# A change to a kernel

A Trainium2 kernel in raw Bass. Each change is traced through the code before it is run; then its result is given, and at the end why.

## The inputs

From the reference program:

~~~python
kernel_name = 'mk_early_fusion_d1_tok_img1024_r4_8b0485'
~~~

The reference program's inputs, by name, type and shape:

~~~text
x: float32 [4, 512, 256, 4]
txt: float32 [4, 512, 256]
L0_tok_weight: float32 [256, 4]
L0_tok_weighted_sum: float32 [256, 256]
L0_attn_Wq: float32 [256, 1024]
L0_attn_Wk: float32 [256, 1024]
L0_attn_Wv: float32 [256, 1024]
L0_attn_Wg: float32 [256, 1024]
L0_attn_bg: float32 [1024]
L0_attn_Wo: float32 [1024, 256]
L0_ffn_wqkv: float32 [2, 256, 1536]
L0_ffn_q_scale: float32 [2, 64]
L0_ffn_k_scale: float32 [2, 64]
L0_ffn_wo: float32 [2, 512, 256]
L0_ffn_ln_g: float32 [2, 256]
L0_ffn_ln_b: float32 [2, 256]
L0_ffn_w1: float32 [2, 256, 1364]
L0_ffn_b1: float32 [2, 1364]
L0_ffn_w2: float32 [2, 682, 256]
L0_ffn_b2: float32 [2, 256]
~~~

## The kernel

This version passes the check below. Parts that the changes do not touch are left out, as marked.

~~~python
import concourse.bass as bass
from concourse import mybir
from contextlib import ExitStack
F32 = mybir.dt.float32
F32R = mybir.dt.float32r
BF16 = mybir.dt.bfloat16
I32 = mybir.dt.int32
ALU = mybir.AluOpType
ACT = mybir.ActivationFunctionType
AX = mybir.AxisListType
P = 128
B, N, D = 4, 1024, 256
NIMG = 512
DP = 4
TB = N // P
T = B * TB
KC = D // P
HEADS, DH = 16, 64
INNER = HEADS * DH
PAIRS = HEADS // 2
LH = 8
LINNER = LH * DH
# ... lines 23 to 37 left out
class Memory:
# ... lines 39 to 46 left out
        self.norm = self.wa + 81920
        self.tail = self.norm + 384
        self.end = nc.sbuf_usable_end
    def place(self, at, end, *wanted):
        out = []
        for name, shape, dt in wanted:
            size = 2 if dt == BF16 else 4
            for n in shape[1:]:
                size *= n
            out.append(self.nc.alloc_sbuf_tensor_at(name, shape, dt, offset=at))
            at += (size + 31) // 32 * 32
            assert at <= end, (name, at, end)
        return out, at
# ... lines 60 to 63 left out
        self.sem, self.credit = sem, credit
    def after(self, n):
        return self.sem, self.credit + n
# ... lines 67 to 70 left out
        self.eng, self.sem, self.base, self.n = eng, sem, 0, 0
# ... lines 72 to 87 left out
    for _ in range(count):
        nc.tensor.transpose(K.ps[:, bank, 0:P], K.ident[:], K.ident[:])
def rsqrt(nc, chain, out, tmp, val, steps=3):
    chain(nc.vector.tensor_scalar(out.bitcast(I32), val.bitcast(I32), -0.5, RSQRT_SEED, ALU.mult, ALU.add))
    for _ in range(steps):
        newton(nc, chain, out, tmp, val)
def newton(nc, chain, out, tmp, val):
    chain(nc.vector.tensor_tensor(tmp, out, out, ALU.mult))
    chain(nc.vector.scalar_tensor_tensor(tmp, tmp, -0.5, val, ALU.mult, ALU.mult))
    chain(nc.vector.scalar_tensor_tensor(out, tmp, 1.5, out, ALU.add, ALU.mult))
class Stats:
    def __init__(self, st, n, groups, mean, rstd, tmp, dev):
        self.st, self.n, self.groups, self.mean, self.rstd, self.tmp, self.dev = st, n, groups, mean, rstd, tmp, dev
# ... lines 101 to 103 left out
    def variance(self, nc, chain):
        n, g = self.n, self.groups
# ... lines 106 to 108 left out
        chain(nc.vector.tensor_scalar(mean, rstd, 1.0 / g, None, ALU.mult))
        chain(nc.vector.tensor_tensor(dev, v[:, :, :, 1], mean.unsqueeze(2).to_broadcast([P, n, g]), ALU.subtract))
        chain(nc.vector.tensor_tensor(dev, dev, dev, ALU.mult))
        chain(nc.vector.tensor_reduce(tmp, dev, AX.X, ALU.add))
        chain(nc.vector.tensor_reduce(rstd, v[:, :, :, 2], AX.X, ALU.add))
        chain(nc.vector.tensor_scalar(rstd, rstd, 1.0 / D, LN_EPS, ALU.mult, ALU.add))
        chain(nc.vector.scalar_tensor_tensor(dev[:, :, 0], tmp, 1.0 / g, rstd, ALU.mult, ALU.add))
    def deviation(self, nc, chain):
        rsqrt(nc, chain, self.rstd, self.tmp, self.dev[:, :, 0])
def tok_phase(nc, s, mem, K, A):
    ps = K.ps
# ... lines 120 to 122 left out
    (xin, xth), _ = mem.place(mem.x, mem.const, ("tok_x", [P, SLOTS, NC, P], F32), ("tok_xT_hi", [P, SLOTS, NC, P], F32R))
    base = K.attn_base
    (wh, wl), at = mem.place(
        mem.tail + 8192, mem.end, ("tok_w_hi", [P, NC, D], F32R), ("tok_w_lo", [P, NC, D], F32R))
    assert at <= K.attn_xn_at
    (warm,), _ = mem.place(K.attn_xn_at + 2048, mem.end, ("tok_warm", [P, D], BF16))
    (wraw, ws, wrow, xtl), _ = mem.place(
# ... lines 130 to 134 left out
    with nc.Block() as block:
        @block.sync
        def _(sp):
# ... lines 138 to 141 left out
            def weight(k):
                raw, source = K.attn_raw[k]
                for r, c in zip(raw, source):
# ... lines 145 to 163 left out
            for n in range(SLOTS, JT * B):
# ... lines 165 to 179 left out
            sp.wait_ge(*s.kept_in.after(16 * (B - 1 + 1)))
# ... lines 181 to 184 left out
        def _(act):
            def w_hi(d):
                act.wait_ge(*s.tok_wraw.after(d + 1))
                w = slice(d * KC, (d + 1) * KC)
# ... lines 189 to 204 left out
            for n in range(JT * B):
                if n + 2 < JT * B:
# ... lines 207 to 210 left out
                if n == JT * B - 3:
                    act.wait_ge(*s.tok_lo.after(JT * B - 2))
                    act.wait_ge(*s.tok_mm.after(JT * B - 3))
# ... lines 214 to 223 left out
        def _(dve):
            chain = Chain(dve, s.tok_dve.sem)
            norm = K.attn_norm
            def w_raw(d):
# ... lines 228 to 230 left out
                wide = wrow[:, d:d + 1, :].to_broadcast([P, KC, D])
                nc.vector.tensor_tensor(wraw[:, d * KC:(d + 1) * KC, :], ws[:], wide, ALU.mult).then_inc(s.tok_wraw.sem, 1)
            def w_lo(d):
                dve.wait_ge(*s.tok_whi.after(d + 1))
                w = slice(d * KC, (d + 1) * KC)
# ... lines 236 to 240 left out
            def first_norm(j):
                if j >= FIRST:
                    dve.wait_ge(*a.attn_t_done.after(j - FIRST + 1))
                nc.vector.tensor_scalar(xn[:, j % 2, 0:P], K.H[:, j, 0:P], norm.mean[:, j:j + 1], norm.rstd[:, j:j + 1],
                                        ALU.subtract, ALU.mult)
                nc.vector.tensor_scalar(xn[:, j % 2, P + 1:D], K.H[:, j, P + 1:D], norm.mean[:, j:j + 1],
                                        norm.rstd[:, j:j + 1], ALU.subtract, ALU.mult).then_inc(a.attn_xn.sem, 1)
            def first_low(j):
                dve.wait_ge(*a.attn_t_hi.after(j + 1))
                if j == 0:
                    dve.wait_ge(*s.tok_mm.after(JT * B - 1))
                    dve.wait_ge(*s.tok_lo.after(JT * B))
                nc.vector.tensor_tensor(xnl[:, j], xn[:, j], f32(xnh[:, j]), ALU.subtract)
                cols = slice(j * P, (j + 1) * P)
                nc.vector.tensor_tensor(xt_lo[:, :, cols], ps[:, 6 + j, 0:D].rearrange("p (c t) -> p c t", c=KC),
                                        f32(xt_hi[:, :, cols]), ALU.subtract).then_inc(a.attn_t_done.sem, 1)
# ... lines 257 to 268 left out
            for n in range(2, JT * B):
                x_lo(n)
                if n in (5, 6, 7, 8):
                    first = 2 * (n - 5)
                    if n == 7:
                        dve.wait_ge(*s.txt_in.after(32))
                    elif n < 7:
                        dve.wait_ge(*s.tok_h.after(first + 2))
                    for j in (first, first + 1):
                        last = nc.vector.bn_stats(norm.st[:, j, :], K.H[:, j, :])
                if n == 8:
                    chain(last)
                if n == 9:
                    norm.variance(nc, chain)
                if n == 11:
                    norm.deviation(nc, chain)
# ... lines 285 to 302 left out
        def _(pe):
# ... lines 304 to 315 left out
            for n in range(JT * B):
                if n == JT * B - 2:
# ... lines 318 to 325 left out
def attention_phase(nc, s, mem, K, A):
    ps = K.ps
    H = K.H
    wh, wl, wv = K.attn_wh, K.attn_wl, K.attn_wv
    woh, wol, woraw = K.attn_woh, K.attn_wol, K.attn_woraw
    KEY, Q, GATE = range(3)
    OC = DH + 1
# ... lines 333 to 338 stand in the diff
        ("attn_tanh", [P, 2, INNER], F32), ("attn_out", [P, 2, INNER], F32))
    gt = og[:]
    (kl, kh), at = mem.place(
# ... lines 342 to 357 stand in the diff
    def xt_fill(b, j):
        return j if isinstance(b, int) and b == 0 else fills(b - 1, False)[0](j // 2 + 1, 6 + j % 2)
    def xt_high(b, j):
        return j if isinstance(b, int) and b == 0 else fills(b - 1, False)[1](j // 2 + 1, 4 + j % 2)
    def batches(eng, batch):
        for b in range(B):
            batch(b, b == 0, b == B - 1)
    with nc.Block() as block:
        @block.sync
        def _(sp):
# ... lines 368 to 370 left out
            sp.wait_ge(*s.attn_g_mm.after(TB * B))
# ... lines 372 to 377 left out
        def _(pool):
            nc.gpsimd.tensor_copy(wv[:, 1, :, DH:OC], K.ident[:, 0:1].unsqueeze(1).to_broadcast([P, 2 * PAIRS, 1])
                                  ).then_inc(s.attn_set.sem, 1)
        @block.scalar
        def _(act):
# ... lines 383 to 390 left out
            def exp_(n, at):
                act.wait_ge(*s.attn_a_full.after(n + 1))
                act.wait_ge(*s.attn_feat.room(n, 2))
                nc.scalar.activation(ex[:, at % 2], ps[:, at % 2], ACT.Exp).then_inc(s.attn_exp.sem, 1)
            def key_high(b, j):
                for half in range(2):
                    act.wait_ge(*s.attn_feat.after(AB * b + 2 * j + half + 1))
# ... lines 398 to 404 stand in the diff
                                         ACT.Tanh, scale=0.5).then_inc(s.attn_b_done.sem, 1)
            def ot_hi(b, last, u, which):
                t_fill = fills(b, last)[0]
                for half in range(2):
                    k = 3 * which + half
                    act.wait_ge(*s.attn_t_full.after(t_fill(u, k) + 1))
                    nc.scalar.activation(oth[:, 4 * half:4 * half + 4, :].rearrange("p c t -> p (c t)"),
                                         ps[:, 6 + k % 2], ACT.Copy).then_inc(s.attn_t_hi.sem, 1)
            def take_g(b):
                act.wait_ge(*s.attn_g_mm.after(TB * b + TB))
                for half in range(2):
                    for c in range(KC):
                        nc.scalar.activation(gt[:, c, half * HALF:(half + 1) * HALF], ps[:, 2 + 2 * c + half],
                                             ACT.Copy).then_inc(s.attn_gt.sem, 1)
            def batch(b, first, last):
                for j in range(TB):
                    for half in range(2):
                        exp_(AB * b + 2 * j + half, half)
                    if first and j + 2 < TB:
                        x_high(b, j + 2)
                    if not first and j == 0:
                        ot_hi(b - 1, False, STAGES, 0)
                    key_high(b, j)
                    if not first and j == 1:
                        ot_hi(b - 1, False, STAGES, 1)
                    if not first and j in (2, 3):
                        x_high(b, j + 4)
                    if first and j in (2, 3):
                        K.high_part(act, s, 3, j - 2)
                    if first and j == 5:
                        nc.scalar.activation(woh[:], woraw[:], ACT.Copy).then_inc(s.attn_wo_hi.sem, 1)
                exp_(AB * b + 16, 0)
                take_g(b)
                for u in range(STAGES):
                    for f in range(0 if u else 1, 2):
                        exp_(AB * b + 16 + 4 * u + f, f)
                    if u:
                        ot_hi(b, last, u, 0)
                    for f in range(2, 4):
                        exp_(AB * b + 16 + 4 * u + f, f)
# ... lines 445 to 458 left out
            t_full, t_hi = (f(STAGES, 0) for f in fills(B - 1, True))
            for k in range(4):
                act.wait_ge(*s.attn_t_full.after(t_full + k + 1))
                nc.scalar.activation((oth, oth2)[k // 2][:, k % 2 * 4:k % 2 * 4 + 4, :].rearrange("p c t -> p (c t)"),
                                     ps[:, 6 + k % 2], ACT.Copy).then_inc(s.attn_t_hi.sem, 1)
        @block.vector
        def _(dve):
            chain = Chain(dve, s.attn_dve.sem)
            def normalise(b, j):
# ... lines 468 to 470 left out
                nc.vector.tensor_scalar(xn[:, j % 2, 0:P], H[:, tile, 0:P], mean[:, j:j + 1], rs[:, j:j + 1],
                                        ALU.subtract, ALU.mult)
                nc.vector.tensor_scalar(xn[:, j % 2, P + 1:D], H[:, tile, P + 1:D], mean[:, j:j + 1], rs[:, j:j + 1],
                                        ALU.subtract, ALU.mult).then_inc(s.attn_xn.sem, 1)
            def next_tile(b, j):
                return TB * b + j if isinstance(b, int) else bass.ds(TB * b + j, 1)
            def low(b, j):
                dve.wait_ge(*s.attn_t_hi.after(xt_high(b, j) + 1))
                nc.vector.tensor_tensor(xnl[:, j], xn[:, j % 2], f32(xnh[:, j]), ALU.subtract)
                cols = slice(j * P, (j + 1) * P)
                nc.vector.tensor_tensor(xtl[:, :, cols], ps[:, 6 + j % 2, 0:D].rearrange("p (c t) -> p c t", c=KC),
                                        f32(xth[:, :, cols]), ALU.subtract).then_inc(s.attn_t_done.sem, 1)
            def feature(n, at, dst):
                dve.wait_ge(*s.attn_exp.after(n + 1))
                chain(nc.vector.tensor_scalar(ex[:, at % 2], ex[:, at % 2], 1.0, None, ALU.min))
                src, e = ps[:, at % 2], ex[:, at % 2]
# ... lines 487 to 489 left out
            def key_features(b, j):
                wait(dve, s.attn_g_mm, TB * b + j - 1)
                for half in range(2):
                    feature(AB * b + 2 * j + half, half, kraw[:, j % 2, half * HALF:(half + 1) * HALF])
            def key_low(b, j):
                for half in range(2):
                    cols = slice(half * HALF, (half + 1) * HALF)
                    dve.wait_ge(*s.attn_khi.after(2 * TB * b + 2 * j + half + 1))
                    nc.vector.tensor_tensor(kl[:, j % 2, cols], kraw[:, j % 2, cols], f32(kh[:, j % 2, cols]),
                                            ALU.subtract).then_inc(s.attn_klo.sem, 1)
            def ot_lo(b, last, u, which):
                t_hi = fills(b, last)[1]
                for half in range(2):
                    dve.wait_ge(*s.attn_t_hi.after(t_hi(u, 2 * which + half) + 1))
                    m = slice(4 * half, 4 * half + 4)
                    nc.vector.tensor_tensor(otl[:, m, :].rearrange("p c t -> p (c t)"), ps[:, 6 + (3 * which + half) % 2],
                                            f32(oth[:, m, :].rearrange("p c t -> p (c t)")),
                                            ALU.subtract).then_inc(s.attn_t_done.sem, 1)
            def residual(b, last, u, which):
                dve.wait_ge(*s.attn_t_full.after(fills(b, last)[0](u, 3 * which + 2) + 1))
                tile = H[:, bass.ds(TB * b + 2 * u - 2 + which, 1), :]
                nc.vector.tensor_tensor(tile, ps[:, 6 + which % 2:7 + which % 2, 0:D], tile,
                                        ALU.add).then_inc(s.attn_t_done.sem, 1)
            def h_stats(b, last, u):
                dve.wait_ge(*s.attn_t_done.after(fills(b, last)[0](u, 5) + 1))
# ... lines 515 to 535 stand in the diff
                for g in range(2):
                    done = nc.vector.tensor_copy(kv[:, g * PG:(g + 1) * PG, :],
                                                 ps[:, 4 + g, 0:PG * OC].rearrange("p (m c) -> p m c", c=OC))
                done.then_inc(s.attn_kv.sem, 1)
            EARLY = TB * (B - 1)
            early = K.tile_stats(0, EARLY)
            def query_feature(b, u, f):
                feature(AB * b + 16 + 4 * u + f, f, qt[:, 2 * f:2 * f + 2, :])
            def batch(b, first, last):
                for j in range(TB):
                    key_features(b, j)
                    if first:
                        if j + 2 < TB:
                            low(b, j + 2)
                        if j + 3 < TB:
# ... lines 551 to 557 stand in the diff
                    if first and j >= TB - 2:
                        K.low_part(dve, nc.vector, s, 3, j - TB + 2)
                    if not first and j == 1:
                        ot_lo(b - 1, False, STAGES, 1)
                        normalise(b, 6)
                        normalise(b, 7)
                    if not first and j in (1, 2):
                        h_stats(b - 1, False, STAGES - 2 + j)
                    if not first and j in (2, 3):
                        low(b, j + 4)
                    if not last:
                        done = nc.vector.bn_stats(st[:, j, :], H[:, next_tile(b + 1, j), :])
                if not last:
                    chain(done)
                query_feature(b, 0, 0)
                query_feature(b, 0, 1)
                early.variance(nc, chain) if last else norm.variance(nc, chain)
                if first:
# ... lines 576 to 578 left out
                query_feature(b, 0, 2)
                query_feature(b, 0, 3)
                if last:
                    early.deviation(nc, chain)
                    chain(nc.vector.scalar_tensor_tensor(K.l_shift[:, 0:EARLY], K.l_mean[:, 0:EARLY], -1.0,
                                                         K.l_rstd[:, 0:EARLY], ALU.mult, ALU.mult))
# ... lines 585 to 599 stand in the diff
                    if not last:
                        for w in range(2):
                            normalise(b + 1, 2 * u - 2 + w)
                    elif u == 1:
                        dve.wait_ge(*K.local_s[0].const_in.after(16 * len(K.tables(0) + K.signs)))
                        for k in range(3):
                            done = K.scale_table(k)
                        chain(done)
                    else:
                        for k in range(2 * u - 4, 2 * u - 2):
                            dve.wait_ge(*K.local_s[0].w_hi.after(k + 1))
                            nc.vector.tensor_tensor(K.local_l[:, K.quarters[k]], K.local_raw[:, K.quarters[k]],
                                                    f32(K.local_h[:, K.quarters[k]]), ALU.subtract)
# ... lines 613 to 620 stand in the diff
                            low(b + 1, 2 * u - 2 + w)
            batches(dve, batch)
            t_full, t_hi = (f(STAGES, 0) for f in fills(B - 1, True))
            def last_lo(which):
                for k in (2 * which, 2 * which + 1):
                    dve.wait_ge(*s.attn_t_hi.after(t_hi + k + 1))
                    m = slice(k % 2 * 4, k % 2 * 4 + 4)
                    hi, lo = (v[:, m, :].rearrange("p c t -> p (c t)") for v in ((oth, otl), (oth2, otl2))[which])
                    nc.vector.tensor_tensor(lo, ps[:, 6 + k % 2], f32(hi), ALU.subtract).then_inc(s.attn_t_done.sem, 1)
            def last_residual(which):
# ... lines 631 to 637 stand in the diff
            for which in range(2):
                last_residual(which)
            dve.wait_ge(*s.attn_t_done.after(t_full + 6))
            for w in range(2):
                nc.vector.bn_stats(K.h_stats[:, T - 2 + w], H[:, T - 2 + w])
        @block.tensor
        def _(pe):
# ... lines 645 to 652 left out
            def rows(w, tile, bank0, full, free, count, halves=(0, 1)):
                for half in halves:
                    cols = slice(half * HALF, (half + 1) * HALF)
                    pe.wait_ge(*free.room(count + half, 2))
                    for c in range(KC):
                        t = slice(tile * P, (tile + 1) * P)
                        last = matmul3(nc, ps[:, bank0 + half], xth[:, c, t], xtl[:, c, t],
                                       wh[:, w, c, cols], wl[:, w, c, cols], c == 0, c == KC - 1)
                    last.then_inc(full.sem, 1)
            def keys(b, j):
                pe.wait_ge(*s.attn_t_done.after(xt_fill(b, j) + 1))
                rows(KEY, j, 0, s.attn_a_full, s.attn_feat, AB * b + 2 * j)
            def gates(b, n, halves=(0, 1)):
                rows(GATE, n, 2, s.attn_b_full, s.attn_b_done, GB * b + 2 * n, halves)
            def g_products(b, j):
                pe.wait_ge(*s.attn_klo.after(2 * TB * b + 2 * j + 2))
                if j == 0:
                    pe.wait_ge(*s.attn_b_done.after(GB * b))
                    pe.wait_ge(*s.attn_o.after(OB * b))
                for c in range(KC):
                    x = slice(c * P, (c + 1) * P)
                    for half in range(2):
                        cols = slice(half * HALF, (half + 1) * HALF)
                        last = matmul3(nc, ps[:, 2 + 2 * c + half], xnh[:, j, x], xnl[:, j, x],
                                       kh[:, j % 2, cols], kl[:, j % 2, cols], j == 0, j == TB - 1)
                last.then_inc(s.attn_g_mm.sem, 1)
            def kv_products(b):
                for g in range(2):
                    pe.wait_ge(*s.attn_gt.after(4 * b + 2 * g + 2))
                    for m in range(g * PG, (g + 1) * PG):
                        for c in range(KC):
                            for e in range(2):
                                h = 2 * m + e
                                last = nc.tensor.matmul(ps[e * DH:(e + 1) * DH, 4 + g, m % PG * OC:(m % PG + 1) * OC],
# ... lines 687 to 689 left out
            def queries(b, u, f):
                n = AB * b + 16 + 4 * u + f
                pe.wait_ge(*s.attn_feat.room(n, 2))
                for i in range(2):
                    m = 2 * f + i
                    for c in range(KC):
                        t = slice(2 * u * P, (2 * u + 2) * P)
                        last = matmul3(nc, ps[:, f % 2, i * 2 * P:(i + 1) * 2 * P], wh[:, Q, c, m * P:(m + 1) * P],
# ... lines 698 to 721 stand in the diff
                    for i in range(4):
                        m = 4 * half + i
                        done = nc.tensor.transpose(ps[:, 6 + k % 2, i * P:(i + 1) * P],
                                                   og[:, which, m * P:(m + 1) * P], K.ident[:])
                    done.then_inc(s.attn_t_full.sem, 1)
            def out_products(b, last, u, which):
                k = 3 * which + 2
                pe.wait_ge(*s.attn_t_done.after(fills(b, last)[0](u, k)))
                for m in range(PAIRS):
                    done = matmul3(nc, ps[:, 6 + k % 2, 0:D], oth[:, m, :], otl[:, m, :], woh[:, m, :], wol[:, m, :],
                                   m == 0, m == PAIRS - 1)
                done.then_inc(s.attn_t_full.sem, 1)
            def batch(b, first, last):
                keys(b, 0)
                if not first:
                    out_transposes(b - 1, False, STAGES, 0)
                for j in range(TB):
                    if first and j + 2 < TB:
                        xt(b, j + 2)
                    if not first and j == 1:
                        out_transposes(b - 1, False, STAGES, 1)
                    if not first and j in (2, 3):
# ... lines 744 to 746 left out
                    if not first and j < 2:
                        out_products(b - 1, False, STAGES, j)
                    if j == TB - 1:
                        if first:
# ... lines 751 to 753 left out
                    g_products(b, j)
                queries(b, 0, 1)
                kv_products(b)
                queries(b, 0, 2)
                queries(b, 0, 3)
                if first:
# ... lines 760 to 772 stand in the diff
                    queries(b, u, 1)
                    out_transposes(b, last, u, 0)
                    queries(b, u, 2)
                    queries(b, u, 3)
                    if first and u == 1:
                        pe.wait_ge(*s.attn_wo_lo.after(1))
                    out_products(b, last, u, 0)
# ... lines 780 to 792 stand in the diff
                    elif u == STAGES - 1:
                        out_transposes(b, last, STAGES, 0)
            batches(pe, batch)
            fill = fills(B - 1, True)[0](STAGES, 0)
            pe.wait_ge(*s.attn_o.after(OB * B))
            for k in (2, 3):
                pe.wait_ge(*s.attn_t_done.room(fill + k, 2))
                for i in range(4):
                    m = 4 * (k - 2) + i
                    done = nc.tensor.transpose(ps[:, 6 + k % 2, i * P:(i + 1) * P], og[:, 1, m * P:(m + 1) * P], K.ident[:])
                done.then_inc(s.attn_t_full.sem, 1)
            for which, (hi, lo) in enumerate(((oth, otl), (oth2, otl2))):
                pe.wait_ge(*s.attn_t_done.after(fill + 2 + 2 * which))
                pe.wait_ge(*s.attn_t_done.room(fill + 4 + which, 2))
                for m in range(PAIRS):
                    done = matmul3(nc, ps[:, 6 + which, 0:D], hi[:, m, :], lo[:, m, :], woh[:, m, :], wol[:, m, :],
                                   m == 0, m == PAIRS - 1)
                done.then_inc(s.attn_t_full.sem, 1)
# ... lines 811 to 814 left out
def local_phase(nc, s, mem, K, A, layer):
    ps, X, H = K.ps, K.X, K.H
    wh, wl, woh, wol = K.qkv_h, K.qkv_l, K.wo_h, K.wo_l
    XW = P + 2
    HF = DH // 2
    ms = K.mlp_s[layer]
    (xc, xt, sq, t1, t2, qt, kt, vv, pm, pt, on, spread, oth, otl), at = mem.place(
# ... lines 822 to 829 left out
    assert at <= K.mlp_small
    (idle, one, ss, rn, tmp, nb, rsum, rinv), at = mem.place(
# ... lines 832 to 836 left out
    assert at <= K.top
# ... lines 838 to 843 left out
    QK, V, TQ, OT = 0, 2, 3, 7
# ... lines 845 to 858 left out
    with nc.Block() as block:
# ... lines 860 to 885 left out
        def _(pool):
# ... lines 887 to 892 left out
            def spread_out(t):
                wait(pool, s.r_t, t)
                pool.wait_ge(*s.inverted.after(t + 1))
                wide = rinv[:].unsqueeze(2).to_broadcast([P, LH, DH])
                nc.gpsimd.tensor_tensor(spread[:].rearrange("p (h d) -> p h d", d=DH), wide,
                                        one[:].unsqueeze(2).to_broadcast([P, LH, DH]), ALU.mult).then_inc(s.spread.sem, 1)
            def window(t, late=True):
# ... lines 900 to 905 left out
                for a in range(2):
                    v = t1[:, a].rearrange("p (h d) -> p h d", d=DH)
                    nc.gpsimd.tensor_tensor(v, v, rn[:, a * LH:(a + 1) * LH].unsqueeze(2).to_broadcast([P, LH, DH]),
                                            ALU.mult).then_inc(s.rotated.sem, 1)
# ... lines 910 to 920 left out
        def _(act):
# ... lines 922 to 950 left out
            def step(n, r, a, b, c, d, piece=None):
                if d:
                    wait(act, s.o_norm, n - 2)
                    wait(act, s.y_full, n - 3)
                    nc.scalar.activation(oth[:], on[:], ACT.Copy).then_inc(s.o_hi.sem, 1)
# ... lines 956 to 961 left out
                if b:
                    for k, dst in enumerate((qt[:], kt[:, :, 1 - r])):
# ... lines 964 to 996 left out
        def _(dve):
            chain = Chain(dve, s.dve.sem)
            def x_lo(t, r):
# ... lines 1000 to 1003 left out
                nc.vector.tensor_scalar(xt[:, r, :, XW - 1:XW], f32(xt[:, 1 - r, :, 2 * XW - 3:2 * XW - 2]), flag, None,
                                        ALU.mult).then_inc(s.x_done.sem, 1)
# ... lines 1006 to 1013 left out
            first = Stats(m_st[:], 4, 4, m_mean[:], m_rs[:], m_tmp[:], m_dev[:])
            def first_stats():
# ... lines 1016 to 1019 left out
                for j in range(4):
                    done = nc.vector.bn_stats(m_st[:, j, 6:12], m_sh[:, 0, j])
                chain(done)
                first.finish(nc, chain)
            def first_norm():
                wait(dve, s.v_full, T)
                for j in range(4):
                    nc.vector.tensor_scalar(m_hn[:, j, 0:P], X[:, j, 0:P], m_mean[:, j:j + 1],
                                            m_rs[:, j:j + 1], ALU.subtract, ALU.mult)
                    done = nc.vector.tensor_scalar(m_hn[:, j, P:D], m_sh[:, 0, j], m_mean[:, j:j + 1], m_rs[:, j:j + 1],
                                                   ALU.subtract, ALU.mult)
                done.then_inc(ms.normed.sem, 1)
            def score(t, h, mask):
                pair, e = h // 2, h % 2
                bank, at = (QK if pair < 2 else TQ) + e, pair % 2 * 2 * P
                last = nc.vector.tensor_tensor_reduce(
                    pm[:, pair, e * 2 * P:(e + 1) * 2 * P], ps[:, bank, at:at + 2 * P],
# ... lines 1037 to 1039 left out
            def rnorm(k):
                if k == 0:
                    return nc.vector.tensor_scalar(ss[:], ss[:], 1e-24, None, ALU.max)
                if k == 1:
                    return nc.vector.tensor_scalar(rn[:].bitcast(I32), ss[:].bitcast(I32), -0.5, RSQRT_SEED,
                                                   ALU.mult, ALU.add)
                if k % 3 == 2:
                    return nc.vector.tensor_tensor(tmp[:], rn[:], rn[:], ALU.mult)
                if k % 3 == 0:
                    return nc.vector.scalar_tensor_tensor(tmp[:], tmp[:], -0.5, ss[:], ALU.mult, ALU.mult)
                return nc.vector.scalar_tensor_tensor(rn[:], tmp[:], 1.5, rn[:], ALU.add, ALU.mult)
# ... lines 1051 to 1053 left out
            def step(n, r, a, b, c, d):
# ... lines 1055 to 1058 left out
                if c:
                    wait(dve, s.exped, 4 * (n - 1))
                    wait(dve, s.spread, n - 2)
                    nc.vector.reciprocal(rinv[:], rsum[:]).then_inc(s.inverted.sem, 1)
                if d:
                    wait(dve, s.o_hi, n - 2)
                    wait(dve, s.y_full, n - 3)
                    nc.vector.tensor_tensor(otl[:], on[:], f32(oth[:]), ALU.subtract).then_inc(s.o_done.sem, 1)
# ... lines 1067 to 1118 left out
                if c:
                    wait(dve, s.o_full, n - 1)
                    wait(dve, s.r_out, n - 1)
                    nc.vector.tensor_tensor(on[:], ps[:, OT], on[:], ALU.mult).then_inc(s.o_norm.sem, 1)
# ... lines 1123 to 1127 left out
            def late_stats():
                if layer == 0:
                    late = TB * (B - 1)
                    K.tile_stats(late, T).finish(nc, chain)
                    nc.vector.scalar_tensor_tensor(nmr[:, late:T], K.l_mean[:, late:T], -1.0, rs[:, late:T], ALU.mult,
                                                   ALU.mult).then_inc(s.stats.sem, 1)
# ... lines 1134 to 1147 left out
            for c in range(KC):
                dve.wait_ge(*ms.n_t.after(c + 1))
                nc.vector.tensor_scalar(m_hf[:, c], ps[:, c], K.lg[:, layer, c:c + 1], K.lb[:, layer, c:c + 1],
                                        ALU.mult, ALU.add).then_inc(ms.hf.sem, 1)
# ... lines 1152 to 1156 left out
        def _(pe):
# ... lines 1158 to 1163 left out
            def project(r, w, bank):
                cols = slice(w * LINNER, (w + 1) * LINNER)
                for c in range(KC):
                    at = XW * c - c
# ... lines 1168 to 1170 left out
            def score(half, own):
# ... lines 1172 to 1174 left out
                for pair in (2 * half, 2 * half + 1):
                    at = pair % 2 * 2 * P
# ... lines 1177 to 1212 left out
            def step(n, r, a, b, c, d):
                first, second = (isinstance(n, int) and n == k for k in range(2))
# ... lines 1215 to 1257 left out
                if d:
                    wait(pe, s.o_done, n - 2)
                    for m in range(LPAIRS):
                        cols = slice(m * P, (m + 1) * P)
# ... lines 1262 to 1296 left out
def mlp_tiles(mem, K, layer):
    G = 4
    GT = G * P
    n = f"m{layer}_"
    large, at = mem.place(
# ... lines 1302 to 1307 left out
    small, at = mem.place(K.mlp_small, mem.end, (n + "stats", [P, G, 12], F32),
# ... lines 1309 to 1311 left out
def mlp_phase(nc, s, mem, K, A, layer, last_layer):
    ps, X = K.ps, K.X
    w1h, w1l, w2h, w2l = K.w1_h, K.w1_l, K.w2_h, K.w2_l
    G = 4
    GT = G * P
    NG = T // G
# ... lines 1318 to 1333 left out
    with nc.Block() as block:
# ... lines 1335 to 1382 left out
        def _(act):
            def hidden_hi(c, at):
                act.wait_ge(*s.u.after(at + 1))
                act.wait_ge(*s.w2_done.room(at, 2))
# ... lines 1387 to 1412 left out
        def _(dve):
            chain = Chain(dve, s.dve.sem)
            norm = Stats(st[:], G, 4, mean[:], rs[:], tmp[:], dev[:])
            def stats(g, r):
                first = G * (g % NG)
# ... lines 1418 to 1425 left out
            def normalise(g, r):
                first = G * (g % NG)
# ... lines 1428 to 1433 left out
            def scaled(count):
                for c in range(KC):
                    dve.wait_ge(*s.n_t.after(KC * count + c + 1))
                    nc.vector.tensor_scalar(hf[:, c], ps[:, 6 + c], K.lg[:, layer, c:c + 1], K.lb[:, layer, c:c + 1],
                                            ALU.mult, ALU.add).then_inc(s.hf.sem, 1)
# ... lines 1439 to 1442 left out
            def hidden(c, at, between=None):
                bank, rows, col = 2 * (c % 2), rest(c), c if c < HC else 2 * HC
                dve.wait_ge(*s.gelu.after(at + 1))
                if c < HC:
                    done = nc.vector.scalar_tensor_tensor(uf[:, c % 2], ps[:, bank], K.b1[:, layer, col:col + 1],
                                                          gl[:, c % 2], ALU.add, ALU.mult)
                else:
                    for out, cols in HALVES:
                        done = nc.vector.scalar_tensor_tensor(ufr[out], ps[rows, bank, cols], K.b1[rows, layer, col:col + 1],
                                                              gl[rows, c % 2, cols], ALU.add, ALU.mult)
                done.then_inc(s.u.sem, 1)
                between and between()
                dve.wait_ge(*s.u_hi.after(at + 1))
# ... lines 1456 to 1500 left out
        def _(pe):
# ... lines 1502 to 1517 left out
            def down(c, at):
                pe.wait_ge(*s.u_lo.after(at + 1))
                out = [ps[:, 4 + j // 2, j % 2 * D:(j % 2 + 1) * D] for j in range(G)]
                if c < HC:
                    for j in range(G):
                        cols = slice(j * P, (j + 1) * P)
                        last = matmul3(nc, out[j], uh[:, c % 2, cols], ul[:, c % 2, cols], w2h[:, c], w2l[:, c],
                                       c == 0 and j % 2 == 0, False)
                else:
                    for j in range(G // 2):
                        cols = slice(j * P, (j + 1) * P)
# ... lines 1529 to 1577 left out
class AttentionCounts:
    def __init__(self, count, tok):
# ... lines 1580 to 1598 left out
        self.attn_b_done = count("attn_b_done", 2)
        self.attn_g_mm = Count(tok.based.sem, 4)
        self.attn_kv = Count(tok.tok_ws.sem, 16)
        self.attn_o_full = count("attn_o_full")
        self.attn_o = count("attn_o", 4)
# ... lines 1604 to 1697 left out
def build(nc, names, aps, out):
    mem = Memory(nc)
    ctx = ExitStack()
    with ctx:
# ... lines 1702 to 1707 left out
        K = Kept()
# ... lines 1709 to 1714 left out
        K.ps = ctx.enter_context(nc.psum_tensor("ps", [P, 8, 512], F32))
        (K.H, K.X), _ = mem.place(mem.h, mem.const, ("h", [P, T, D], F32), ("x", [P, T, D], F32))
        (K.ident, K.b1, K.lg, K.lb, K.h_stats), _ = mem.place(
            mem.const, mem.wb, ("ident", [P, P], F32),
            ("ffn_b1", [P, 2, 2 * HC + 1], F32), ("ffn_ln_g", [P, 2, KC], F32),
            ("ffn_ln_b", [P, 2, KC], F32), ("h_stats", [P, T, 6], F32))
        (K.attn_wh, K.attn_wl, K.attn_wv, K.attn_woh, K.attn_wol), K.attn_rest = mem.place(
            mem.wa, mem.norm, ("attn_w_hi", [P, 3, KC, INNER], F32R), ("attn_w_lo", [P, 3, KC, INNER], F32R),
            ("attn_wv", [P, KC, 2 * PAIRS, DH + 1], F32),
            ("attn_wo_hi", [P, PAIRS, D], F32R), ("attn_wo_lo", [P, PAIRS, D], F32R))
        (K.attn_wraw,), at = mem.place(mem.wa + 3 * KC * INNER * 4, mem.norm, ("attn_w_raw", [P, 3, KC, INNER], F32))
        (K.attn_woraw,), _ = mem.place(K.attn_rest - PAIRS * D * 4, mem.norm, ("attn_wo_raw", [P, PAIRS, D], F32))
        wide = [w.rearrange("(c p) n -> c p n", p=P) for w in (A.attn_Wk, A.attn_Wv, A.attn_Wq, A.attn_Wg)]
        K.attn_raw = [[(K.attn_wv[:, c, :, 0:DH], K.attn_wraw[:, k - (k > 1), c])[k != 1] for c in range(KC)]
                      for k in range(4)]
        K.attn_raw = [(raw, [w[c].rearrange("p (h n) -> p h n", n=DH) if k == 1 else w[c] for c in range(KC)])
                      for k, (raw, w) in enumerate(zip(K.attn_raw, wide))]
        K.attn_wo_raw = (K.attn_woraw[:], A.attn_Wo.rearrange("(m p) n -> p m n", p=P))
        (K.attn_xth, K.attn_xtl), K.attn_x_end = mem.place(
            mem.x, mem.const, ("attn_xT_hi", [P, KC, N], F32R), ("attn_xT_lo", [P, KC, N], F32R))
        K.attn_xn_parts = mem.wb + 4 * INNER * 4
        (K.attn_xnh, K.attn_xnl), _ = mem.place(
            K.attn_xn_parts, mem.wa, ("attn_xn_hi", [P, TB, D], F32R), ("attn_xn_lo", [P, TB, D], F32R))
        K.attn_xn_at = mem.tail + 24576
        (K.attn_xn,), _ = mem.place(K.attn_xn_at, mem.end, ("attn_xn", [P, 2, D], F32))
        (K.attn_base,), _ = mem.place(mem.tail, mem.end, ("tok_base", [P, 2, INNER], F32))
        K.attention_s = attention_s
# ... lines 1742 to 1750 left out
        def subtract_base(dve, s, k, c):
# ... lines 1752 to 1758 left out
            done = nc.vector.tensor_tensor(raw, raw, row, ALU.subtract)
            if c == KC - 1:
                done.then_inc(s.based.sem, 1)
# ... lines 1762 to 1770 left out
        K.set_row, K.subtract_base, K.high_part, K.low_part = set_row, subtract_base, high_part, low_part
        (mean, rs, tmp, dev, st), _ = mem.place(
            mem.norm, mem.tail, ("attn_mean", [P, TB], F32), ("attn_rstd", [P, TB], F32),
            ("attn_tmp", [P, TB], F32), ("attn_dev", [P, TB, 2], F32), ("attn_stats", [P, TB, 6], F32))
        K.attn_norm = Stats(st[:], TB, 2, mean[:], rs[:], tmp[:], dev[:])
        F = HC * P
        K.ffn_consts = []
# ... lines 1778 to 1787 left out
        (K.local_h, K.local_l), _ = mem.place(mem.wb, mem.wa, ("local_w_hi", [P, LW], F32R), ("local_w_lo", [P, LW], F32R))
        (K.local_raw,), _ = mem.place(mem.wb + LW * 4, mem.wa, ("local_w_raw", [P, LW], F32))
        K.qkv_h, K.qkv_l, K.qkv_raw = (w[:, 0:QW].rearrange("p (c n) -> p c n", c=KC)
                                       for w in (K.local_h, K.local_l, K.local_raw))
        K.wo_h, K.wo_l, K.wo_raw = (w[:, QW:LW].rearrange("p (m n) -> p m n", n=D)
                                    for w in (K.local_h, K.local_l, K.local_raw))
        K.local_piece = LW // (T // 4)
        (K.w_h, K.w_l), K.mlp_end = mem.place(mem.wa, mem.norm, ("ffn_w_hi", [P, FW], F32R), ("ffn_w_lo", [P, FW], F32R))
        (K.w_raw,), _ = mem.place(mem.wa + FW * 4, mem.norm, ("ffn_w_raw", [P, FW], F32))
# ... lines 1797 to 1800 left out
        K.w1_h, K.w1_l, K.w1_raw = w1_of(K.w_h), w1_of(K.w_l), w1_of(K.w_raw)
        K.w2_h, K.w2_l, K.w2_raw = w2_of(K.w_h), w2_of(K.w_l), w2_of(K.w_raw)
# ... lines 1803 to 1816 left out
        K.mlp_small, K.mlp_small_end = 204480, 204864
        (K.mask_e, K.mask_o, K.mask_prev), K.local_small = mem.place(
            K.mlp_small_end, mem.end, ("mask_even", [P, 2 * P], F32), ("mask_odd", [P, 2 * P], F32),
            ("mask_prev", [P, P], F32))
        K.top = mem.tail + 20544
        (K.cos, K.sin, K.l_mean, K.l_rstd, K.l_shift, K.l_tmp, K.l_dev, K.qks, K.flags, K.negs), _ = mem.place(
            K.top, mem.end, ("rope_c", [P, TB, 2, DH], F32), ("rope_s", [P, TB, 2, DH], F32), ("l_mean", [P, T], F32),
            ("l_rstd", [P, T], F32), ("l_shift", [P, T], F32), ("l_tmp32", [P, T], F32), ("l_dev", [P, T, 2], F32),
            ("l_qkscale", [P, 2, DH], F32), ("l_flags", [P, T // 2], F32), ("l_negs", [P, T // 2], F32))
        K.quarters = [slice(i, i + LW // 4) for i in range(0, LW, LW // 4)]
        K.signs = [(K.flags[:], A.flags), (K.negs[:], A.negs)]
        K.masks = [(K.mask_prev[:], A.mask_prev), (K.mask_o[:, P:2 * P], A.mask_cur), (K.mask_e[:, 0:P], A.mask_cur),
                   (K.mask_o[:, 0:P], A.mask_prev)]
# ... lines 1830 to 1843 left out
        K.tables, K.scale_table, K.tile_stats = tables, scale_table, tile_stats
        K.local_s, K.mlp_s = local_s, mlp_s
# ... lines 1846 to 1859 left out
def arrays(inputs):
# ... lines 1861 to 1885 left out
    first = np.arange(T // 2) % (TB // 2) == 0
# ... lines 1887 to 1901 left out
~~~

## The check

Each version is built for the chip and then run in the instruction-level simulator with its race detector on. The run must end, and the outputs must be finite and agree with the reference within bounds. A version can fail by a data race, a semaphore race, a deadlock, NaN or inf, wrong values, a read of memory that it has not written, or a refusal by the build. The simulator fills memory that was never written with NaN and refuses most reads of bytes that still belong to an earlier tile.

## Change 1, to the kernel above

~~~diff
--- before.py
+++ after.py
@@ -333,6 +333,9 @@
     PG = PAIRS // 2
     HALF = INNER // 2
     STAGES = TB // 2
+    CUTS = (0, 5, 11, 16)
+    GROUPS = len(CUTS) - 1
+    MOST = max(z - a for a, z in zip(CUTS, CUTS[1:]))
     xth, xtl, xnh, xnl, xn = K.attn_xth, K.attn_xtl, K.attn_xnh, K.attn_xnl, K.attn_xn
     (th, og), _ = mem.place(
         K.attn_x_end, mem.const,
@@ -342,16 +345,19 @@
         mem.wb, mem.wa, ("attn_k_lo", [P, 2, INNER], F32R), ("attn_k_hi", [P, 2, INNER], F32R))
     assert at == K.attn_xn_parts
     (kraw,), _ = mem.place(mem.wb, mem.wa, ("attn_k", [P, 2, INNER], F32))
-    (kv, o1), _ = mem.place(K.attn_rest, mem.norm, ("attn_kv", [P, PAIRS, OC], F32), ("attn_o1", [P, 2, HALF], F32))
+    (kv,), _ = mem.place(K.attn_rest, mem.norm, ("attn_kv", [P, PAIRS, OC], F32))
     (qt, ex, oth, otl, z, zd), _ = mem.place(
         mem.tail, K.attn_xn_at, ("attn_qT", [P, PAIRS, 2 * P], F32), ("attn_exp", [P, 2, 512], F32),
         ("attn_oT_hi", [P, PAIRS, P], F32R), ("attn_oT_lo", [P, PAIRS, P], F32R),
-        ("attn_z", [P, 2 * PG], F32), ("attn_den", [P, 2 * PG], F32))
+        ("attn_z", [P, 2 * MOST], F32), ("attn_den", [P, 2 * MOST], F32))
     (oth2,), _ = mem.place(mem.x, mem.const, ("attn_oT_hi_last", [P, PAIRS, P], F32R))
     (otl2,), _ = mem.place(mem.x + KC * N * 4, mem.const, ("attn_oT_lo_last", [P, PAIRS, P], F32R))
     norm = K.attn_norm
     mean, rs, st = norm.mean, norm.rstd, norm.st
-    AB, GB, FB, OB, TF, TH = 32, 16, 16, 32, 32, 24
+    AB, GB, FB, OB, TF, TH = 32, 16, STAGES * GROUPS, STAGES * 2 * GROUPS, 32, 24
+    def gated_by(b, u, which):
+        covered = sum(a < (which + 1) * PAIRS for a in CUTS[:-1])
+        return OB * b + 2 * GROUPS * u + 2 * covered
     def fills(b, last):
         per, high = (6, 4) if last else (8, 6)
         return (lambda u, k: TB + TF * b + per * (u - 1) + k), (lambda u, k: TB + TH * b + high * (u - 1) + k)
@@ -398,7 +404,7 @@
                     cols = slice(half * HALF, (half + 1) * HALF)
                     nc.scalar.activation(kh[:, j % 2, cols], kraw[:, j % 2, cols], ACT.Copy).then_inc(s.attn_khi.sem, 1)
             def tanh_(b, n, halves=(0, 1)):
-                act.wait_ge(*s.attn_o.after(OB * b + 4 * (n - 1)))
+                act.wait_ge(*s.attn_o.after(gated_by(b, n // 2 - 1, n % 2)))
                 for half in halves:
                     act.wait_ge(*s.attn_b_full.after(GB * b + 2 * n + half + 1))
                     nc.scalar.activation(th[:, n % 2, half * HALF:(half + 1) * HALF], ps[:, 2 + half],
@@ -515,21 +521,22 @@
                 for w in range(2):
                     tile = bass.ds(TB * b + 2 * u - 2 + w, 1)
                     nc.vector.bn_stats(K.h_stats[:, tile], H[:, tile])
-            def gated(b, n, *groups):
+            def gated(b, u, *groups):
                 for g in groups:
-                    done = OB * b + 4 * n + 2 * g
-                    dve.wait_ge(*s.attn_o_full.after(FB * b + 2 * n + g + 1))
-                    out = ps[:, 4:6, 0:PG * OC].rearrange("p e (m c) -> p m e c", c=OC)
-                    heads = (lambda v: v.rearrange("p (m e) -> p m e", e=2).unsqueeze(3))
+                    done = OB * b + 2 * GROUPS * u + 2 * g
+                    first, size = CUTS[g], CUTS[g + 1] - CUTS[g]
+                    cols = slice(first * P, (first + size) * P)
+                    dve.wait_ge(*s.attn_o_full.after(FB * b + GROUPS * u + g + 1))
+                    out = ps[:, 4:6, 0:size * OC].rearrange("p e (m c) -> p m e c", c=OC)
+                    heads = (lambda v: v[:, 0:2 * size].rearrange("p (m e) -> p m e", e=2).unsqueeze(3))
+                    o = og[:].rearrange("p w n -> p (w n)")[:, cols]
                     chain(nc.vector.tensor_scalar(heads(zd[:]), out[:, :, :, DH:OC], 1e-6, 2.0 * DH ** 0.5, ALU.max, ALU.mult))
-                    chain(nc.vector.reciprocal(z[:], zd[:]))
-                    nc.vector.tensor_tensor(o1[:, g].rearrange("p (m e d) -> p m e d", e=2, d=DH), out[:, :, :, 0:DH],
-                                            heads(z[:]).to_broadcast([P, PG, 2, DH]), ALU.mult).then_inc(s.attn_o.sem, 1)
+                    chain(nc.vector.reciprocal(z[:, 0:2 * size], zd[:, 0:2 * size]))
+                    nc.vector.tensor_tensor(o.rearrange("p (m e d) -> p m e d", e=2, d=DH), out[:, :, :, 0:DH],
+                                            heads(z[:]).to_broadcast([P, size, 2, DH]), ALU.mult).then_inc(s.attn_o.sem, 1)
                     dve.wait_ge(*s.attn_o.after(done + 1))
-                    if g == 0:
-                        dve.wait_ge(*s.attn_b_done.after(GB * b + 2 * n + 2))
-                    cols = slice(g * HALF, (g + 1) * HALF)
-                    nc.vector.scalar_tensor_tensor(og[:, n % 2, cols], th[:, n % 2, cols], 1.0, o1[:, g],
+                    dve.wait_ge(*s.attn_b_done.after(GB * b + 4 * u + -(-(first + size) // PG)))
+                    nc.vector.scalar_tensor_tensor(o, th[:].rearrange("p w n -> p (w n)")[:, cols], 1.0, o,
                                                    ALU.add, ALU.mult).then_inc(s.attn_o.sem, 1)
             def take_kv(b):
                 dve.wait_ge(*s.attn_kv_mm.after(b + 1))
@@ -551,7 +558,7 @@
                             normalise(b, j + 3)
                     elif j == 0:
                         ot_lo(b - 1, False, STAGES, 0)
-                        gated(b - 1, TB - 1, 1)
+                        gated(b - 1, STAGES - 1, 2)
                     elif j < 3:
                         residual(b - 1, False, STAGES, j - 1)
                     key_low(b, j)
@@ -585,15 +592,14 @@
                 else:
                     norm.deviation(nc, chain)
                 gated(b, 0, 0, 1)
-                gated(b, 1, 0)
                 for u in range(1, STAGES):
                     query_feature(b, u, 0)
                     if u == 1:
-                        gated(b, 1, 1)
+                        gated(b, 0, 2)
                     query_feature(b, u, 1)
                     ot_lo(b, last, u, 0)
                     if u > 1:
-                        gated(b, 2 * u - 1, 1)
+                        gated(b, u - 1, 2)
                     query_feature(b, u, 2)
                     query_feature(b, u, 3)
                     residual(b, last, u, 0)
@@ -613,8 +619,7 @@
                     if u > 1:
                         h_stats(b, last, u - 1)
                     ot_lo(b, last, u, 1)
-                    gated(b, 2 * u, 0, 1)
-                    gated(b, 2 * u + 1, 0)
+                    gated(b, u, 0, 1)
                     residual(b, last, u, 1)
                     if not last:
                         for w in range(2):
@@ -631,7 +636,7 @@
                 dve.wait_ge(*s.attn_t_full.after(t_full + 4 + which + 1))
                 tile = H[:, T - 2 + which:T - 1 + which, :]
                 nc.vector.tensor_tensor(tile, ps[:, 6 + which:7 + which, 0:D], tile, ALU.add).then_inc(s.attn_t_done.sem, 1)
-            gated(B - 1, TB - 1, 1)
+            gated(B - 1, STAGES - 1, 2)
             last_lo(0)
             last_lo(1)
             h_stats(B - 1, True, STAGES - 1)
@@ -698,24 +703,23 @@
                                        wl[:, Q, c, m * P:(m + 1) * P], xth[:, c, t], xtl[:, c, t],
                                        c == 0, c == KC - 1)
                 last.then_inc(s.attn_a_full.sem, 1)
-            def outputs(b, u, which, g):
-                n = 2 * u + which
+            def outputs(b, u, g):
                 pe.wait_ge(*s.attn_feat.after(AB * b + 16 + 4 * u + 4))
                 pe.wait_ge(*s.attn_kv.after(b + 1))
-                pe.wait_ge(*s.attn_o.after(OB * b + 4 * n + 2 * g - 1))
-                for m in range(g * PG, (g + 1) * PG):
+                pe.wait_ge(*s.attn_o.after(OB * b + 2 * GROUPS * u + 2 * g - 1))
+                for k in range(CUTS[g], CUTS[g + 1]):
+                    which, m, at = k // PAIRS, k % PAIRS, (k - CUTS[g]) * OC
                     for half in range(2):
                         tokens = slice(half * DH, (half + 1) * DH)
                         for e in range(2):
                             r = slice(e * DH, (e + 1) * DH)
-                            last = nc.tensor.matmul(ps[tokens, 4 + e, m % PG * OC:(m % PG + 1) * OC],
+                            last = nc.tensor.matmul(ps[tokens, 4 + e, at:at + OC],
                                                     qt[r, m, which * P + half * DH:which * P + (half + 1) * DH], kv[r, m, :],
                                                     start=True, stop=True)
                 last.then_inc(s.attn_o_full.sem, 1)
             def out_transposes(b, last, u, which):
                 t_fill = fills(b, last)[0]
-                n = 2 * (u - 1) + which
-                pe.wait_ge(*s.attn_o.after(OB * b + 4 * n + 4))
+                pe.wait_ge(*s.attn_o.after(gated_by(b, u - 1, which)))
                 for half in range(2):
                     k = 3 * which + half
                     pe.wait_ge(*s.attn_t_done.room(t_fill(u, k), 2))
@@ -760,13 +764,12 @@
                     pe.wait_ge(*s.attn_wlo.after(3 * KC))
                 pe.wait_ge(*s.attn_kv.after(b + 1))
                 gates(b, 0)
-                outputs(b, 0, 0, 0)
+                outputs(b, 0, 0)
                 gates(b, 1, (0,))
-                outputs(b, 0, 0, 1)
+                outputs(b, 0, 1)
                 gates(b, 1, (1,))
-                outputs(b, 0, 1, 0)
                 queries(b, 1, 0)
-                outputs(b, 0, 1, 1)
+                outputs(b, 0, 2)
                 for u in range(1, STAGES):
                     if u > 1:
                         queries(b, u, 0)
@@ -780,13 +783,12 @@
                     gates(b, 2 * u, (0,))
                     out_transposes(b, last, u, 1)
                     gates(b, 2 * u, (1,))
-                    outputs(b, u, 0, 0)
+                    outputs(b, u, 0)
                     gates(b, 2 * u + 1, (0,))
-                    outputs(b, u, 0, 1)
+                    outputs(b, u, 1)
                     gates(b, 2 * u + 1, (1,))
-                    outputs(b, u, 1, 0)
                     out_products(b, last, u, 1)
-                    outputs(b, u, 1, 1)
+                    outputs(b, u, 2)
                     if not last:
                         for w in range(2):
                             xt(b + 1, 2 * u - 2 + w)
~~~

### Trace

**Step 1, hunks in order.**
- New `CUTS = (0, 5, 11, 16)`, `GROUPS` = 3, `MOST` = 6.
- Buffer `o1` goes; `attn_z` and `attn_den` grow from 8 to 12 floats.
- `FB` = 4·3 = 12, `OB` = 4·2·3 = 24; new `gated_by`.
- `tanh_` waits on `attn_o` through `gated_by`.
- `gated` works per stage, on 5, 6 or 5 pairs; its product goes to `og` instead of `o1` (PSUM banks 4 and 5, `z`, `zd`, `th`).
- DVE call sites of `gated` change in the batch start, the stage loop and the tail.
- PE `outputs` is re-indexed by `k` in 0..15; `out_transposes` waits through `gated_by`; PE call order changes.

**Step 2, counts.** Each `gated` group gives `attn_o` two increments, so a stage gives 6 and a batch 24. `covered` for `which` 0 counts the starts 0 and 5 below 8, giving 2; for `which` 1 it gives 3. So `gated_by(b,u,0)` = 24b+6u+4 and `gated_by(b,u,1)` = 24b+6u+6. For `tanh_(b,0)` the stage is -1: 24b-2, which is group 1 of the previous batch's last stage. For b = 0 this is -2, less negative than the earlier -4, so the credit in `count("attn_o", 4)` still suffices if it is a starting value. The DVE's own wait, `done + 1` with `done = 24b+6u+2g`, is met by its multiply alone, as all `attn_o` increments shown come from this queue in order. Final `OB * B` = 96 = 4·24. The counts agree.

**Step 3, shapes and PSUM.** The largest group uses 6·65 = 390 fp32 columns, inside one 512-column bank. `out` is [P,size,2,65], `heads(z)` is [P,size,2,1], and `o` holds size·128 columns in (m e d) order, matching `k*P`. `heads` slices `0:2*size`, at most 12 floats. Every matmul has `start=True, stop=True`, so clearing the bank's bits loses no sum. Before overwriting banks 4 and 5, PE waits for `attn_o` 24b+6u+2g-1, the preceding group's multiply, its last PSUM read. No collision there.

**Step 4, does the gate arrive in time?** `attn_b_done` counts half tiles of 4 pairs. Group ends 5, 11 and 16 give ceilings 2, 3 and 4. Group 1 reads `th` up to pair 10, which lies in the third half; that suffices. The `tanh_` overwrite of `th[:, n % 2]` waits for the groups covering that tile one stage earlier, which closes the WAR.

**Step 5, is `og` overwritten too soon, now that the multiply writes it?** `out_transposes(b, last, u, 1)` precedes `outputs(b, u, 0)` on PE, and DVE waits for `attn_o_full` from that output. The Trainium skill's TensorE page says matmuls start and complete in program order, so the reads are over. `gt = og[:]` is the same memory: `kv_products(b)` reads it, and `take_kv` waits for `attn_kv_mm` before any `gated(b, 0, ...)`. At the batch edge `gated(b - 1, STAGES - 1, 2)` writes pairs 11..15, tile 1 columns 3..7, while the first transposes read tile 0. Disjoint.

**Step 6, `qt` reuse.** Group 2 reads `m` 3..7 of tile 1, and `query_feature(b, u, 1)` writes `m` 2 and 3 before `gated(b, u-1, 2)` for u > 1. Could it write early? Its feature needs `attn_exp`, which needs `attn_a_full` from `queries(b, u, 1)`, issued on PE after `outputs(b, u-1, 2)`. For u = 1, `query_feature(b,1,0)` writes only `m` 0 and 1, whose readers `gated(b,0,0,1)` has awaited, and `gated(b,0,2)` precedes feature 1. Ordered.

**Step 7, deadlock.** `queries(b,1,0)` ahead of `outputs(b,0,2)` needs only stage 0's third query feature, produced before `gated(b,0,0,1)`. `out_products(b,last,u,1)` needs five `attn_t_done` steps of its stage, and DVE's `ot_lo(b,last,u,1)` comes before `gated(b,u,0,1)`. `outputs(b,u,2)` needs group 1's multiply, which needs only `outputs(b,u,1)`, already issued. No cycle appears; lines 445 to 458, the ACT calls of `tanh_`, are left out.

**Step 8, placement, in bytes from `mem.tail`.**
- `attn_qT` 8·256·4 = 8192, ending at 8192.
- `attn_exp` 4096, ending at 12288.
- `attn_oT_hi` and `attn_oT_lo` 4096 each, ending at 20480.
- `attn_z` was 32 bytes and `attn_den` 32, ending at 20544.
- Now each is 48 bytes, padded to 64: `attn_z` 20480..20544, `attn_den` 20544..20608, live bytes up to 20592.

The assert against `K.attn_xn_at` (24576) passes. But does anything else start at 20544? `K.top = mem.tail + 20544`, and the first tensor placed there is `K.cos`, `("rope_c", [P, TB, 2, DH], F32)`, 4096 bytes. The old end met `K.top` exactly; now all live bytes of `zd` are the first 12 floats of `K.cos`, in every partition.

**Step 9, are both live together?** In the last batch at u = 1, DVE runs `dve.wait_ge(*K.local_s[0].const_in.after(16 * len(K.tables(0) + K.signs)))` and then `K.scale_table(k)`. So the next phase's tables arrive by DMA during attention. The sync engine's visible gate is `sp.wait_ge(*s.attn_g_mm.after(TB * B))`, passed once the last batch's G products finish. After that point DVE runs `gated(3,0,0,1)` and `gated(3,0,2)`, writing and reading `zd`, before its `const_in` wait. No printed line orders those accesses against the DMA into `K.cos`.

**Step 10, could a hidden line order them?** Lines 368 to 370, lines 372 to 377 and the body of `tables` are left out; `K.cos` being one of the tables follows from its place beside the rope tensors and the scaling, not from a printed list. Even with the load ordered earlier, `gated(3,1,0,1)` and later groups write `zd` after the `const_in` wait, so `cos` entries would be replaced by denominators. Under either order the bytes clash.

**Step 11, weighing.** Counts, `og`, `qt` and queue order hold. The fault is the 64-byte growth past `K.top`. The forecast is an unordered DMA write of `rope_c` against DVE's `attn_den` accesses, reported as a data race first; wrong rotation values would be the second face.

Verdict before the run: it fails with a data race (chance of passing: 5 in 100).

### Result

The version failed with a data race.

~~~text
RaceCondition: Single-core race (core 0)
WRITE(attn_den_1045) without proper synchronization with prior op WRITE(rope_c_83) that updates s_l0_const_in to 16, but this WRITE only waited on s_l0_const_in >= 0. The prior op is SDMA packets on HWDGE queue of SP (qSPDynamicHW) engines 0,1,2,3,4,5,6,7,8,9,10,11,12,13,14,15 (#56 on engine 0).
Prior Instruction I-1068 :  SP DMACopy out=[dt.float32@rope_c_83_set:[[1024, 128], [1, 1024]]] in=[dt.float32@rope_cos_set:[[1024, 128], [1, 1024]]] queue=qSPDynamicHW mode=Copy oob_is_err=True cce_op=AluOpType.bypass single_packet=False ant_dge_precooked=True  update:S[s_l0_const_in]+=16
Current Instruction I-3538 : DVE TensorScalarPtr wait:S[s_attn_o_full]>=37 out=[dt.float32@attn_den_1045_set:[[12, 128], [1, 10]]] in=[dt.float32@ps_set+2112:[[4096, 128], [65, 5], [512, 2]], 0.000001, 16] op0=AluOpType.max reverse0=False op1=AluOpType.mult reverse1=False apply_transpose=False is_tensor_scalar_addr=False is_scalar_tensor_tensor=False is_tensor_tensor_scan=False negate_second_output=False  update:S[s_attn_dve]++1
~~~

## Trying a fix

Step 8 found this: `attn_den` now begins at 20544, where `K.top` puts `rope_c`. The message names both, and wait `>= 0` as step 9 expected. Scratch must end at 20544; an in-place reciprocal does that without depending on unseen placements.

~~~diff
--- before.py
+++ after.py
@@ -347,8 +347,8 @@
     (kraw,), _ = mem.place(mem.wb, mem.wa, ("attn_k", [P, 2, INNER], F32))
     (kv,), _ = mem.place(K.attn_rest, mem.norm, ("attn_kv", [P, PAIRS, OC], F32))
-    (qt, ex, oth, otl, z, zd), _ = mem.place(
+    (qt, ex, oth, otl, z), _ = mem.place(
         mem.tail, K.attn_xn_at, ("attn_qT", [P, PAIRS, 2 * P], F32), ("attn_exp", [P, 2, 512], F32),
         ("attn_oT_hi", [P, PAIRS, P], F32R), ("attn_oT_lo", [P, PAIRS, P], F32R),
-        ("attn_z", [P, 2 * MOST], F32), ("attn_den", [P, 2 * MOST], F32))
+        ("attn_z", [P, 2 * MOST], F32))
     (oth2,), _ = mem.place(mem.x, mem.const, ("attn_oT_hi_last", [P, PAIRS, P], F32R))
     (otl2,), _ = mem.place(mem.x + KC * N * 4, mem.const, ("attn_oT_lo_last", [P, PAIRS, P], F32R))
@@ -531,6 +531,6 @@
                     heads = (lambda v: v[:, 0:2 * size].rearrange("p (m e) -> p m e", e=2).unsqueeze(3))
                     o = og[:].rearrange("p w n -> p (w n)")[:, cols]
-                    chain(nc.vector.tensor_scalar(heads(zd[:]), out[:, :, :, DH:OC], 1e-6, 2.0 * DH ** 0.5, ALU.max, ALU.mult))
-                    chain(nc.vector.reciprocal(z[:, 0:2 * size], zd[:, 0:2 * size]))
+                    chain(nc.vector.tensor_scalar(heads(z[:]), out[:, :, :, DH:OC], 1e-6, 2.0 * DH ** 0.5, ALU.max, ALU.mult))
+                    chain(nc.vector.reciprocal(z[:, 0:2 * size], z[:, 0:2 * size]))
                     nc.vector.tensor_tensor(o.rearrange("p (m e d) -> p m e d", e=2, d=DH), out[:, :, :, 0:DH],
                                             heads(z[:]).to_broadcast([P, size, 2, DH]), ALU.mult).then_inc(s.attn_o.sem, 1)
~~~

One 48-byte `attn_z`, padded to 64, fills 20480 to 20544 and meets `K.top` exactly. The chained reciprocal reads and writes the same elements. The new risk is the next group's denominators overwriting `z` too early, but the wait for `done + 1` already covers the multiply that reads it. Counts stay unchanged; the left-out ACT calls remain the main doubt about a hidden second fault. Chance of passing: 88 in 100.

The patched version passed the check.

The run confirms that the version with one in-place `z` passes; it was not run on a chip. The patch cures the fault: no scratch of this placement reaches `K.top`, and no wait was added. It gives up the separate `attn_den` buffer and keeps the 5, 6, 5 grouping and the removal of `o1`. The padded slot of `z` now ends exactly where `rope_c` begins, so any further growth of `MOST` beyond 8 pairs would bring the overlap back.

## Why change 1 failed

Tensors placed by fixed offset must share no bytes in which the data of both are live; the assert in `place` tests only the end passed to it. Before the change, two buffers of `2 * PG` floats each made the scratch end at `K.top`, and no printed wait orders the use of the scratch in `gated(3,0,0,1)` and `gated(3,0,2)` against the load of `rope_c`. A chip would be harmed (not run): by the Trainium skill's DMA page a DMA's data is known to have landed only once its completion semaphore has the full count, which the reported write does not wait for, and later groups would in any case overwrite table entries.

The trace in hindsight. The forecast was right; steps 8 and 9 decided it. Step 10 took the load of `K.cos` through `tables` from its place beside the rope tensors; the message settles that SP loads `rope_c` and raises `s_l0_const_in`. Steps 7 and 9 also leaned on left-out lines. Step 7 was wrong that group 1's multiply needs only `outputs(b,u,1)`: in DVE order it also stands behind group 0's wait for `attn_b_done`. PE issues the gates for that wait earlier, and the patched version, with the same order of calls, ran to its end. The second fault of step 10, denominators left in the table by `gated(3,1,0,1)` and later groups, was not run as such; the patched version does not have it, since it has no `attn_den` and its `attn_z` stays below `K.top`.

To carry over. When a change enlarges, moves or adds a tensor placed at a fixed offset, work out the bytes that it and the tensors placed after it now take, and compare them with every other tensor in that region whose data may be live, not only with the end that the placement asserts.
